# A change to a kernel

A Trainium2 kernel in Tile for eight cores. Each change is traced through the code before it is run; then its result is given, and at the end why.

## The inputs

From the reference program:

~~~python
kernel_name = 'mk_conv_attn_hybrid_d2_conv_nhwc128_90e233'
def setup_float32(seed: int = 0):
    np.random.seed(seed)
    _w = jnp.asarray
    def _rec_inputs():
        import jax
        import jax.numpy as jnp
        _gk = jax.random.key(0)
        x = -0.0005207 + 1.001 * jax.random.normal(jax.random.fold_in(_gk, 1), (4, 32, 128, 128), jnp.float32)
        return x
    x = _rec_inputs()
    def _L0_conv_setup():
        import jax, jax.numpy as jnp
        import numpy as np
        R = 2
        key = jax.random.key(0)
        k1, k2 = jax.random.split(key)
        x = jax.random.normal(k1, (4, 32, 128, 128), dtype=jnp.float32)
        gamma = jax.random.normal(k2, (1,), dtype=jnp.float32)
        return {'x': x, 'gamma': gamma}
    _L0_conv_all = _L0_conv_setup()
    _L0_conv_in = {k: v for k, v in _L0_conv_all.items() if k in ('gamma', )}
    del _L0_conv_all
    def _L1_attn_setup():
        import jax, jax.numpy as jnp
        import numpy as np
        B, N, D = (8, 8192, 128)
        H, KQ = (8, 64)
        key = jax.random.key(0)
        k1, k2, k3, k4 = jax.random.split(key, 4)
        std = 0.02
        x = jax.random.normal(k1, (B, N, D), dtype=jnp.float32)
        Wk = jax.random.normal(k2, (H, KQ, D), dtype=jnp.float32) * std
        Wq = jax.random.normal(k3, (H, KQ, D), dtype=jnp.float32) * std
        Wv = jax.random.normal(k4, (H, D, D), dtype=jnp.float32) * std
        return {'x': x, 'Wk': Wk, 'Wq': Wq, 'Wv': Wv}
    _L1_attn_all = _L1_attn_setup()
    _L1_attn_in = {k: v for k, v in _L1_attn_all.items() if k in ('Wk', 'Wq', 'Wv', )}
    del _L1_attn_all
    def _L1_ffn_setup():
        import jax, jax.numpy as jnp
        import numpy as np
        B, N, D, C, E, K = (8, 8192, 128, 128, 8, 2)
        key = jax.random.key(0)
        k0, k1, k2 = jax.random.split(key, 3)
        x = jax.random.normal(k0, (B, N, D), dtype=jnp.float32)
        router_w = jax.random.normal(k1, (D, E), dtype=jnp.float32) * 0.05
        router_b = jnp.zeros((E,), dtype=jnp.float32)
        expert_w = jax.random.normal(k2, (E, D, C), dtype=jnp.float32) * (1.0 / np.sqrt(D))
        expert_b = jnp.zeros((E, C), dtype=jnp.float32)
        return {'x': x, 'router_w': router_w, 'router_b': router_b, 'expert_w': expert_w, 'expert_b': expert_b}
    _L1_ffn_all = _L1_ffn_setup()
    _L1_ffn_in = {k: v for k, v in _L1_ffn_all.items() if k in ('router_w', 'router_b', 'expert_w', 'expert_b', )}
    del _L1_ffn_all
    return {
        "x": x,
        "L0_conv_gamma": _L0_conv_in["gamma"],
        "L1_attn_Wk": _L1_attn_in["Wk"],
        "L1_attn_Wq": _L1_attn_in["Wq"],
        "L1_attn_Wv": _L1_attn_in["Wv"],
        "L1_ffn_router_w": _L1_ffn_in["router_w"],
        "L1_ffn_router_b": _L1_ffn_in["router_b"],
        "L1_ffn_expert_w": _L1_ffn_in["expert_w"],
        "L1_ffn_expert_b": _L1_ffn_in["expert_b"],
    }
def setup_inputs():
    return {k: jnp.asarray(v).astype(jnp.bfloat16) for k, v in setup_float32(0).items()}
~~~

## The kernel

This version passes the check below.

~~~python
from concourse import mybir, bass
from concourse.masks import make_identity
from concourse.replica_groups import get_cc_xor_peer_info
ACT = mybir.ActivationFunctionType
ALU = mybir.AluOpType
AX = mybir.AxisListType
ET = mybir.EngineType
f32 = mybir.dt.float32
bf16 = mybir.dt.bfloat16
N_ARMS = 512
CHUNKS = [(0, 4), (4, 4), (8, 4), (12, 2), (14, 2)]
def input_shard_spec():
    return {"x": (("core_a", "core_b"), None, "hbm", None)}
def peer(arm, xor):
    return get_cc_xor_peer_info(arm.logical, xor, node_id_4=arm.node_id_4)
def kernel(tc, ins, outs):
    nc = tc.nc
    out = outs[0]
    x = ins["x"]
    with (
        tc.manual_schedule(engines={ET.PE, ET.Activation, ET.DVE, ET.SP, ET.Pool}),
        tc.sbuf_pool(name="sb", bufs=1) as sb,
        tc.sbuf_pool(name="wk", bufs=4) as wk,
    ):
        T = sb.tile([128, 16, 128], bf16, name="T")
        xs = x[0].rearrange("c (hb k) w -> hb c (k w)", hb=4)
        Tf = T[:].rearrange("p k w -> p (k w)")
        for j in range(4):
            (nc.sync, nc.scalar)[j % 2].dma_start(out=Tf[:, j * 512:j * 512 + 512], in_=xs[:, :, j * 512:j * 512 + 512])
        nc.scalar.preload_act_table_set("natural_log_exp_and_others")
        gam = sb.tile([128, 1], bf16, name="gam")
        wq = sb.tile([128, 4, 128], bf16, name="wq")
        wk_ = sb.tile([128, 4, 128], bf16, name="wk_")
        wv = sb.tile([128, 8, 128], bf16, name="wv")
        we = sb.tile([128, 8, 128], bf16, name="we")
        wr = sb.tile([128, 8], bf16, name="wr")
        rb = sb.tile([128, 8], bf16, name="rb")
        kb = sb.tile([32, 4, 128], bf16, name="kb")
        xres = sb.tile([128, 2, 8, 128], bf16, name="xres")
        ident = sb.tile([128, 128], bf16, name="ident")
        make_identity(nc, ident[:])
        nc.gpsimd.memset(kb[:], 0.0)
        qT = sb.tile([128, 16, 130], bf16, name="qT")
        qTp = sb.tile([128, 16, 130], bf16, name="qTp")
        qn = sb.tile([128, 16, 128], bf16, name="qn")
        qnp = sb.tile([128, 16, 128], bf16, name="qnp")
        nc.gpsimd.memset(qT[:, :, 128:130], 1.0)
        onesb = sb.tile([128, 1], bf16, name="onesb")
        nc.vector.memset(onesb[:], 1.0)
        mone = sb.tile([128, 1], f32, name="mone")
        nc.vector.memset(mone[:], -1.0)
        epsc = sb.tile([128, 1], f32, name="epsc")
        nc.vector.memset(epsc[:], 1e-5)
        cmat = sb.tile([128, 128], bf16, name="cmat")
        gamf = sb.tile([128, 1], f32, name="gamf")
        rbf = sb.tile([128, 8], f32, name="rbf")
        def late_loads():
            nc.sync.dma_start(out=gam[:], in_=ins["L0_conv_gamma"][:].unsqueeze(0).broadcast_to([128, 1]))
            nc.sync.dma_start(out=wq[:], in_=ins["L1_attn_Wq"][:].rearrange("(j a) k d -> (a k) j d", a=2))
            nc.sync.dma_start(out=wk_[:], in_=ins["L1_attn_Wk"][:].rearrange("(j a) k d -> (a k) j d", a=2))
            nc.sync.dma_start(out=wv[:], in_=ins["L1_attn_Wv"][:].rearrange("h e d -> e h d"))
            nc.sync.dma_start(out=we[:], in_=ins["L1_ffn_expert_w"][:].rearrange("e d c -> d e c"))
            nc.sync.dma_start(out=wr[:], in_=ins["L1_ffn_router_w"][:, :])
            nc.sync.dma_start(out=rb[:], in_=ins["L1_ffn_router_b"][:].unsqueeze(0).broadcast_to([128, 8]))
            for k in range(4):
                nc.sync.dma_start(out=kb[k * 8:(k + 1) * 8, k, :], in_=ins["L1_ffn_expert_b"][:, :])
            xr = x[0].rearrange("c (e f h r) w -> e f r c h w", e=2, f=2, r=2)
            for e in range(2):
                for f in range(2):
                    for r in range(2):
                        p0 = f * 64 + r * 32
                        nc.sync.dma_start(out=xres[p0:p0 + 32, e], in_=xr[e, f, r])
        Mpeer = sb.tile([128, 128], bf16, name="Mpeer")
        every = sb.tile([128, 8, 16, 128], bf16, name="every")
        Mb = sb.tile([128, 128], bf16, name="Mb")
        T1p = sb.tile([128, 8, 4, 256], bf16, name="T1p")
        mine = sb.tile([128, 16, 128], bf16, name="mine")
        x1 = sb.tile([128, 2, 8, 128], bf16, name="x1")
        x1s = sb.tile([128, 2, 8, 128], bf16, name="x1s")
        x1sT = sb.tile([128, 2048], bf16, name="x1sT")
        idv = ident[:].rearrange("p (f r c) -> p f r c", f=2, r=2)
        def tokcols(t, e, h):
            return t.rearrange("p (h r e f c) -> p h e f r c", h=2, r=2, e=2, f=2, c=32)[:, h, e]
        with tc.collective(
            replica_groups=[list(range(8))],
            shared_outs=[qnp[:], qTp[:], Mpeer[:], T1p[:], every[:]],
            sems=4 + len(CHUNKS),
        ) as cc:
            st = sb.tile([128, 6, 16], f32, name="st")
            mv = sb.tile([128, 16], f32, name="mv")
            dm = sb.tile([128, 16], f32, name="dm")
            rstd = sb.tile([128, 16], f32, name="rstd")
            def gv(t, A, h):
                if A == 0:
                    return t.rearrange("p (e a g) -> p a e g", e=2, a=2)[:, 0]
                return t.rearrange("p (e a q h) -> p a h e q", e=2, a=2, q=2)[:, 1, h]
            def slots(A, h, xp):
                r = []
                for q in range(2):
                    for e in range(2):
                        for g in ((0, 1) if A == 0 else (h,)):
                            src = None
                            if xp is not None:
                                src = xp[q][:, e, g, :] if A == 0 else xp[h, q][:, e, :]
                            r.append((e, 4 * A + 2 * q + g, src))
                return r
            def ln_stats(A, h, xp):
                for e, s, src in slots(A, h, xp):
                    nc.vector.bn_stats(st[:, :, e * 8 + s], src)
            def ln_agg(A, h):
                mvv, dmv = gv(mv[:], A, h), gv(dm[:], A, h)
                nc.vector.tensor_tensor(dmv, gv(st[:, 1], A, h), gv(st[:, 4], A, h), ALU.subtract)
                nc.vector.tensor_tensor(mvv, gv(st[:, 2], A, h), gv(st[:, 5], A, h), ALU.add)
                nc.vector.tensor_tensor(dmv, dmv, dmv, ALU.mult)
                nc.vector.scalar_tensor_tensor(mvv, dmv, 32.0, mvv, ALU.mult, ALU.add)
            def ln_rstd(A, h):
                mvv = gv(mv[:], A, h)
                nc.scalar.activation(mvv, mvv, ACT.Ln, scale=1.0 / 128, bias=epsc[:])
                nc.scalar.activation(gv(rstd[:], A, h), mvv, ACT.Exp, scale=-0.5)
            def ln_apply(A, h, xp, n_act):
                sl = slots(A, h, xp)
                for i, (e, s, src) in enumerate(sl):
                    if src is None:
                        src = x1[:, e, s, :]
                    r = rstd[:, e * 8 + s:e * 8 + s + 1]
                    if i < len(sl) - n_act:
                        nc.vector.tensor_scalar(x1s[:, e, s, :], src, r, None, ALU.mult)
                    else:
                        nc.scalar.activation(x1s[:, e, s, :], src, ACT.Copy, scale=r)
            def xt_pe(A, tp):
                for q in range(2):
                    for e in range(2):
                        for h in range(2):
                            nc.tensor.transpose(tokcols(tp[:, q * 512:(q + 1) * 512], e, h), x1s[:, e, 4 * A + 2 * q + h, :], ident[:])
            with (
                tc.sbuf_pool(name="sa", bufs=1) as sa,
                tc.sbuf_pool(name="sp", bufs=4) as sp,
                tc.psum_pool(name="pa", bufs=4) as pa,
            ):
                pS_ctx = tc.psum_pool(name="pS", bufs=2)
                pS = pS_ctx.__enter__()
                def bank(name, dt=f32):
                    return pa.tile([128, 512 if dt == f32 else 1024], dt, name=name, tag="a")
                Tv = T[:].rearrange("p (q h r) (w s) -> p q r s h w", q=4, h=2, r=2, s=2)
                d2 = sb.tile([128, 16], f32, name="d2")
                ri = sb.tile([128, 16], f32, name="ri")
                qs = sa.tile([128, 16, 128], bf16, name="qs")
                tps, tns = {}, {}
                def pos_pe(q):
                    tp = bank(f"tp{q}", bf16)
                    for rr in range(4):
                        for h in range(2):
                            nc.tensor.transpose(tp[h * 64:(h + 1) * 64, rr * 128:(rr + 1) * 128],
                                                Tv[:, q, rr % 2, rr // 2, h], ident[:])
                    tps[q] = tp
                def pos_evac(q):
                    nc.vector.tensor_copy(qT[:, q * 4:q * 4 + 4, 0:128].rearrange("p b (r c) -> p b r c", r=4),
                                          tps[q][:, 0:512].rearrange("p (r b c) -> p b r c", r=4, b=4))
                def pos_sq(q, act):
                    for b in range(4):
                        t = q * 4 + b
                        jk = sp.tile([128, 128], bf16, name=f"jk{t}", tag="jk")
                        if b % 2 == 0 or not act:
                            nc.vector.tensor_tensor_reduce(out=jk[:], in0=qT[:, t, 0:128], in1=qT[:, t, 0:128], op0=ALU.mult,
                                                           op1=ALU.add, scale=1.0, scalar=0.0, accum_out=d2[:, t:t + 1])
                        else:
                            nc.scalar.activation(jk[:], qT[:, t, 0:128], ACT.Square, accum_out=d2[:, t:t + 1])
                def pos_ri(q):
                    g = slice(q * 4, q * 4 + 4)
                    nc.scalar.activation(ri[:, g], d2[:, g], ACT.Ln)
                    nc.scalar.activation(ri[:, g], ri[:, g], ACT.Exp, scale=-0.5)
                def pos_scale(q, act):
                    for b in range(4):
                        t = q * 4 + b
                        if b % 2 == 0 or not act:
                            nc.vector.tensor_scalar(qs[:, t, :], qT[:, t, 0:128], ri[:, t:t + 1], None, ALU.mult)
                        else:
                            nc.scalar.activation(qs[:, t, :], qT[:, t, 0:128], ACT.Copy, scale=ri[:, t:t + 1])
                def pos_tn(q):
                    tn = bank(f"tn{q}", bf16)
                    for b in range(4):
                        nc.tensor.transpose(tn[:, b * 128:(b + 1) * 128], qs[:, q * 4 + b, :], ident[:])
                    tns[q] = tn
                def pos_out(q, act=False):
                    dst = qn[:, q * 4:q * 4 + 4, :].rearrange("p a b -> p (a b)")
                    if act:
                        nc.scalar.copy(dst, tns[q][:, 0:512])
                    else:
                        nc.vector.tensor_copy(dst, tns[q][:, 0:512])
                for q in range(4):
                    pos_pe(q)
                pos_evac(0)
                pos_sq(0, True)
                pos_evac(1)
                pos_ri(0)
                pos_sq(1, True)
                pos_scale(0, True)
                pos_tn(0)
                pos_ri(1)
                pos_scale(1, True)
                pos_out(0)
                pos_tn(1)
                pos_out(1)
                pos_evac(2)
                pos_evac(3)
                late_loads()
                own = [0, 1, 2, 3, 8, 4, 9, 5, 10, 6, 11, 7, 12, 13, 14, 15]
                halves = [[("o", t) for t in own] + [("p", t) for t in range(8, 16)] + [("p", t) for t in range(8)],
                          [("o", t) for t in range(8, 16)] + [("p", t) for t in range(8, 16)]]
                steps = [(A, k) for A in range(2) for k in halves[A]]
                Ss = {}
                qB = qn[:, 8:16, :].rearrange("p a (i x) -> p i a x", i=4)
                T1o = sa.tile([128, 8, 4, 256], bf16, name="T1o")
                T1x = sa.tile([128, 8, 4, 256], bf16, name="T1x")
                PBo = sa.tile([128, 8, 4, 256], bf16, name="PBo")
                PBp = sa.tile([128, 8, 4, 256], bf16, name="PBp")
                def score(i):
                    A, (src, t) = steps[i]
                    Sp = pS.tile([128, 1024], f32, name=f"S{i}", tag="S")
                    kt = qn[:, t, :] if src == "o" else qnp[:, t, :]
                    for j in range(2):
                        if A == 0:
                            rhs = qn[:, j * 4:j * 4 + 4, :].rearrange("p a b -> p (a b)")
                        else:
                            rhs = qB[:, 2 * j:2 * j + 2]
                        nc.tensor.matmul(Sp[:, j * 512:(j + 1) * 512], kt, rhs, start=True, stop=True)
                    Ss[i] = Sp
                def mirror(PT, src, a):
                    T1 = T1o if src == "o" else T1x
                    dst = T1[:].rearrange("p b j (a x) -> p a (b j) x", a=8)[:, a]
                    nc.vector.transpose(out=dst, in_=PT[:].rearrange("p (m y) -> p m y", y=32))
                def spread(T1, PB):
                    for i in range(4):
                        for j in range(4):
                            nc.sync.dma_start(out=PB[j * 32:(j + 1) * 32, :, i, :], in_=T1[i * 32:(i + 1) * 32, :, j, :])
                def exchange_p():
                    for arm in tc.SwitchCoreId([ET.Pool], n=N_ARMS):
                        p = peer(arm, 1)
                        cc.remote_dma(T1p[:], T1x[:], remote_sem=cc.sems[3], pid=p.peer_pid,
                                      routing_id=p.peer_routing_id, dma_engine_mask=p.peer_dma_mask)
                    cc.wait_inc(cc.sems[3], 16, acquire=[T1p[:]])
                    spread(T1p, PBp)
                def exchange():
                    for arm in tc.SwitchCoreId([ET.Pool], n=N_ARMS):
                        p = peer(arm, 1)
                        cc.remote_dma(qnp[:], qn[:], remote_sem=cc.sems[0], pid=p.peer_pid,
                                      routing_id=p.peer_routing_id, dma_engine_mask=p.peer_dma_mask)
                        cc.remote_dma(qTp[:], qT[:], remote_sem=cc.sems[1], pid=p.peer_pid,
                                      routing_id=p.peer_routing_id, dma_engine_mask=p.peer_dma_mask)
                    cc.wait_inc(cc.sems[0], 16, acquire=[qnp[:]])
                    cc.wait_inc(cc.sems[1], 16, acquire=[qTp[:]])
                Wd = {}
                def center(w, n):
                    s = sb.tile([128, n], f32, name=f"cs_{w.name}")
                    nc.vector.tensor_reduce(s[:], w[:], AX.X, ALU.add)
                    nc.vector.tensor_scalar(s[:], s[:], 1.0 / 128, None, ALU.mult)
                    o = sb.tile([128, n, 128], bf16, name=f"c_{w.name}")
                    nc.vector.tensor_tensor(o[:], w[:], s[:].unsqueeze(2).broadcast_to([128, n, 128]), ALU.subtract)
                    return o
                AT = sb.tile([128, 8, 128], bf16, name="AT")
                WvT = sb.tile([128, 1024], bf16, name="WvT")
                Wc = sb.tile([128, 1024], bf16, name="Wc")
                Rx = sb.tile([128, 9], bf16, name="Rx")
                def w_center():
                    nc.vector.tensor_scalar(cmat[:], ident[:], -1.0 / 128, None, ALU.add)
                    nc.vector.tensor_copy(gamf[:], gam[:])
                    nc.vector.tensor_copy(rbf[:], rb[:])
                    Wd["q"], Wd["k"], Wd["v"] = center(wq, 4), center(wk_, 4), center(wv, 8)
                def w_at(h2):
                    ps = bank(f"at{h2}")
                    for i in range(4):
                        pr = slice(64 * h2, 64 * h2 + 64)
                        nc.tensor.matmul(ps[:, i * 128:(i + 1) * 128], Wd["k"][pr, i, :], Wd["q"][pr, i, :], start=True, stop=True)
                    nc.vector.tensor_copy(AT[:, h2 * 4:h2 * 4 + 4, :].rearrange("p a b -> p (a b)"), ps[:])
                def w_vt():
                    ps = bank("wvt", bf16)
                    for h in range(8):
                        nc.tensor.transpose(ps[:, h * 128:(h + 1) * 128], Wd["v"][:, h, :], ident[:])
                    nc.vector.tensor_copy(WvT[:], ps[:])
                def w_c(j):
                    ps = bank(f"wc{j}")
                    nc.tensor.matmul(ps[:], cmat[:], we[:].rearrange("p e c -> p (e c)")[:, j * 512:(j + 1) * 512], start=True, stop=True)
                    nc.vector.tensor_copy(Wc[:, j * 512:(j + 1) * 512], ps[:])
                def w_r():
                    ps = bank("wr_")
                    nc.tensor.matmul(ps[:, 0:8], cmat[:], wr[:], start=True, stop=True)
                    nc.vector.tensor_copy(Rx[:, 0:8], ps[:, 0:8])
                    nc.vector.tensor_copy(Rx[:, 8:9], onesb[:])
                xqs = {}
                def post_scale(A, banks):
                    w = 3 - A
                    if A not in xqs:
                        xqs[A] = (sb.tile([128, 8, 128], bf16, name=f"xq{A}"), sb.tile([128, 8], f32, name=f"rc{A}"))
                    xq, rc = xqs[A]
                    av = [a[:, 0:390].rearrange("p (a b) -> p a b", b=130) for a in accs[A]]
                    us = [(j, slice(w * j, min(w * j + w, 8)), min(w, 8 - w * j)) for j in banks]
                    for j, u, n in us:
                        nc.vector.reciprocal(rc[:, u], av[j][:, 0:n, 128])
                    u = slice(us[0][1].start, us[-1][1].stop)
                    nc.vector.tensor_scalar(rc[:, u], rc[:, u], gamf[:], None, ALU.mult)
                    for j, u, n in us:
                        nc.vector.tensor_tensor(xq[:, u, :], av[j][:, 0:n, 0:128],
                                                rc[:, u].unsqueeze(2).broadcast_to([128, n, 128]), ALU.mult)
                def post_a(xp):
                    for q in range(2):
                        nc.tensor.matmul(xp[q], ident[:], xres[:, :, 2 * q:2 * q + 2, :], start=True, stop=False)
                    for q in range(2):
                        for hq in range(4):
                            f = hq % 2
                            for s_ in range(2):
                                o = xp[q][f * 64:f * 64 + 64, hq // 2].rearrange("p h (w s) -> p s (h w)", s=2)[:, s_]
                                nc.tensor.matmul(o, xqs[0][0][:, q * 4 + hq, s_ * 64:s_ * 64 + 64], ident[:],
                                                 start=False, stop=(hq >= 2 and s_ == 1))
                def post_b_res(xp, h):
                    for q in range(2):
                        nc.tensor.matmul(xp[h, q], ident[:], xres[:, :, 4 + 2 * q + h, :], start=(h == 1 or q == 0), stop=False)
                def post_b(xp, i):
                    h, v = i // 2, i % 2
                    idx = ident[:].rearrange("p (e f x) -> p f e x", e=2, f=2)
                    for q in range(2):
                        for f in range(2):
                            for s_ in range(2):
                                o = xp[h, q][f * 64:f * 64 + 64].rearrange("p e (v x s) -> p v s e x", v=2, s=2)[:, v, s_]
                                nc.tensor.matmul(o, xqs[1][0][:, 2 * i + q, s_ * 64:s_ * 64 + 64], idx[:, f],
                                                 start=False, stop=(v == 1 and s_ == 1 and (q == 1 or h == 1)))
                fill = {
                    0: [lambda: pos_sq(2, False), lambda: pos_ri(2)],
                    1: [lambda: pos_scale(2, False), lambda: pos_sq(3, False), lambda: pos_ri(3)],
                    2: [lambda: pos_tn(2), lambda: pos_out(2), lambda: pos_scale(3, False)],
                    4: [lambda: pos_tn(3), lambda: pos_out(3), exchange],
                    18: [lambda: spread(T1o, PBo)],
                    24: [exchange_p, w_center],
                    27: [lambda: w_c(0)], 28: [lambda: w_c(1), w_r], 29: [lambda: w_at(0)], 30: [lambda: w_at(1), w_vt],
                }
                accs = {}
                score(0)
                score(1)
                def av_mm(A, u, lhsT, V, first, last):
                    w = 3 - A
                    nc.tensor.matmul(accs[A][u // w][:, (u % w) * 130:(u % w) * 130 + 129], lhsT, V,
                                     start=(first and u % w == 0), stop=(last and (u % w == w - 1 or u == 7)))
                def vals(src, t):
                    return qT[:, t, 0:129] if src == "o" else qTp[:, t, 0:129]
                for i, (A, (src, t)) in enumerate(steps):
                    first = i in (0, 32)
                    if first:
                        accs[A] = [bank(f"av{A}_{j}") for j in range(3 + A)]
                    PT = sp.tile([128, 1024], bf16, name=f"PT{i}", tag="PT", bufs=6)
                    nc.scalar.activation(PT[:], Ss.pop(i)[:], ACT.Exp, bias=mone[:])
                    if A == 0 and t >= 8:
                        mirror(PT, src, t - 8)
                    for fn in fill.get(i, []):
                        fn()
                    if i + 2 < len(steps):
                        score(i + 2)
                    for u in range(8):
                        av_mm(A, u, PT[:, u * 128:(u + 1) * 128], vals(src, t), first, i == 31)
                    if i == 31:
                        post_scale(0, (0, 1, 2))
                def mirrored(i):
                    for src, PB in (("o", PBo), ("p", PBp)):
                        for t in range(8):
                            for v in range(2):
                                av_mm(1, 2 * i + v, PB[:, t, i, v * 128:(v + 1) * 128], vals(src, t), False, src == "p" and t == 7)
                pS_ctx.__exit__(None, None, None)
                with tc.psum_pool(name="pX", bufs=4) as pX:
                    def xbank(name):
                        return pX.tile([128, 512], f32, name=name, tag="x")
                    def v4(t):
                        return t[:].rearrange("p (e h w) -> p e h w", e=2, h=2)
                    xpA = [v4(xbank(f"xpA{q}")) for q in range(2)]
                    mirrored(0)
                    post_a(xpA)
                    for q in range(2):
                        nc.scalar.copy(x1[:, :, 2 * q:2 * q + 2, :], xpA[q])
                    post_scale(1, (0,))
                    ln_stats(0, 0, xpA)
                    ln_agg(0, 0)
                    ln_rstd(0, 0)
                    mirrored(1)
                    post_scale(1, (1,))
                    ln_apply(0, 0, None, 0)
                    b0 = v4(xbank("xpB0"))
                    xpB = {(0, q): b0[:, q] for q in range(2)}
                    post_b_res(xpB, 0)
                    post_b(xpB, 0)
                    for q in range(2):
                        xpB[1, q] = v4(xbank(f"xpB1{q}"))[:, 0]
                    G = xbank("G")
                    def gram(A, h):
                        sl = slots(A, h, None)
                        for n, (e, sg, _) in enumerate(sl):
                            t = x1s[:, e, sg, :]
                            nc.tensor.matmul(G[:, 0:128], t, t, start=(A == 0 and n == 0), stop=(A == 1 and h == 1 and n == 3))
                    def post_evac(h):
                        for q in range(2):
                            nc.scalar.copy(x1[:, :, 4 + 2 * q + h, :], xpB[h, q])
                    mirrored(2)
                    post_b(xpB, 1)
                    post_scale(1, (2,))
                    ln_stats(1, 0, xpB)
                    ln_agg(1, 0)
                    ln_rstd(1, 0)
                    ln_apply(1, 0, xpB, 4)
                    post_b_res(xpB, 1)
                    post_b(xpB, 2)
                    mirrored(3)
                    post_scale(1, (3,))
                    gram(0, 0)
                    gram(1, 0)
                    post_b(xpB, 3)
                    ln_stats(1, 1, xpB)
                    ln_agg(1, 1)
                    post_evac(0)
                    ln_rstd(1, 1)
                    ln_apply(1, 1, xpB, 2)
                    gram(1, 1)
                    Gb = sb.tile([128, 128], bf16, name="Gb")
                    nc.vector.tensor_copy(Gb[:], G[:, 0:128])
                    post_evac(1)
            with (
                tc.sbuf_pool(name="sq", bufs=1) as sq,
                tc.psum_pool(name="pk", bufs=2) as pk,
                tc.psum_pool(name="py", bufs=4) as py,
                tc.psum_pool(name="po", bufs=2) as po,
            ):
                def small(name, dt=f32):
                    return pk.tile([128, 512 if dt == f32 else 1024], dt, name=name, tag="k")
                def ybank(name):
                    return py.tile([128, 512], f32, name=name, tag="y")
                Ub = sq.tile([128, 1024], bf16, name="Ub")
                xtA = small("xtA", bf16)
                xt_pe(0, xtA)
                for j in range(2):
                    ps = ybank(f"U{j}")
                    nc.tensor.matmul(ps[:], Gb[:], WvT[:, j * 512:(j + 1) * 512], start=True, stop=True)
                    if j == 0:
                        nc.vector.tensor_copy(Ub[:, 0:512], ps[:])
                    else:
                        nc.scalar.copy(Ub[:, 512:1024], ps[:])
                xtB = small("xtB", bf16)
                xt_pe(1, xtB)
                for q in range(2):
                    nc.scalar.copy(x1sT[:, q * 512:(q + 1) * 512], xtA[:, q * 512:(q + 1) * 512])
                Mp = small("Mp")
                for h in range(8):
                    nc.tensor.matmul(Mp[:, 0:128], AT[:, (h % 2) * 4 + h // 2, :], Ub[:, h * 128:(h + 1) * 128], start=(h == 0), stop=(h == 7))
                nc.vector.tensor_copy(Mb[:], Mp[:, 0:128])
                for arm in tc.SwitchCoreId([ET.Pool], n=N_ARMS):
                    p = peer(arm, 1)
                    cc.remote_dma(Mpeer[:], Mb[:], remote_sem=cc.sems[2], pid=p.peer_pid,
                                  routing_id=p.peer_routing_id, dma_engine_mask=p.peer_dma_mask)
                cc.wait_inc(cc.sems[2], 16, acquire=[Mpeer[:]])
                nc.vector.tensor_copy(x1sT[:, 1024:1536], xtB[:, 0:512])
                nc.vector.tensor_copy(x1sT[:, 1536:2048], xtB[:, 512:1024])
                t2T = sq.tile([128, 16, 128], bf16, name="t2T")
                sqT = sq.tile([128, 16, 128], bf16, name="sqT")
                tps = []
                for j in range(4):
                    A, q = j // 2, j % 2
                    tp = ybank(f"t2p{j}")
                    tps.append(tp)
                    n = 0
                    for e in range(2):
                        for h in range(2):
                            nc.tensor.matmul(tokcols(tp[:], e, h), x1[:, e, 4 * A + 2 * q + h, :], idv, start=(n == 0), stop=False)
                            n += 1
                for j in range(4):
                    nc.tensor.matmul(tps[j][:], Mb[:], x1sT[:, j * 512:(j + 1) * 512], start=False, stop=False)
                RP = small("RP")
                RPv = RP[:, 0:160].rearrange("p (k s) -> p k s", s=10)
                for j in range(4):
                    nc.tensor.matmul(tps[j][:], Mpeer[:], x1sT[:, j * 512:(j + 1) * 512], start=False, stop=True)
                for j in range(4):
                    d = t2T[:, j * 4:j * 4 + 4, :].rearrange("p a b -> p (a b)")
                    dq = sqT[:, j * 4:j * 4 + 4, :].rearrange("p a b -> p (a b)")
                    if j % 2 == 0:
                        nc.vector.tensor_copy(d, tps[j][:])
                        nc.vector.tensor_tensor(dq, d, d, ALU.mult)
                    else:
                        nc.scalar.copy(d, tps[j][:])
                        nc.scalar.activation(dq, tps[j][:], ACT.Square)
                m2 = sb.tile([128, 16], f32, name="m2")
                r2 = sb.tile([128, 16], f32, name="r2")
                top = sb.tile([128, 16], f32, name="top")
                rr2 = sb.tile([128, 16], f32, name="rr2")
                lg = sb.tile([128, 16, 8], f32, name="lg")
                ex = sb.tile([128, 16, 8], f32, name="ex")
                l2 = sb.tile([128, 16, 8], f32, name="l2")
                ww = sb.tile([128, 16, 8], f32, name="ww")
                wb = sb.tile([128, 16, 8], bf16, name="wb")
                def router_mm(H):
                    for k in range(8 * H, 8 * H + 8):
                        nc.tensor.matmul(RPv[:, k, 0:9], t2T[:, k, :], Rx[:], start=True, stop=True)
                        nc.tensor.matmul(RPv[:, k, 9:10], sqT[:, k, :], onesb[:], start=True, stop=True)
                def router(H):
                    ks = slice(8 * H, 8 * H + 8)
                    R, m, r, tp_, q_ = RPv[:, ks, :], m2[:, ks], r2[:, ks], top[:, ks], rr2[:, ks]
                    l, e, z, w = lg[:, ks, :], ex[:, ks, :], l2[:, ks, :], ww[:, ks, :]
                    def b8(t):
                        return t.unsqueeze(2).broadcast_to([128, 8, 8])
                    tt = nc.vector.tensor_tensor
                    yield lambda: nc.scalar.activation(m, R[:, :, 8], ACT.Square, scale=128.0 ** -0.5)
                    yield lambda: tt(m, R[:, :, 9], m, ALU.subtract)
                    yield lambda: nc.vector.tensor_scalar(m, m, 0.0, None, ALU.max)
                    def rs():
                        nc.scalar.activation(m, m, ACT.Ln, scale=1.0 / 128, bias=epsc[:])
                        nc.scalar.activation(r, m, ACT.Exp, scale=-0.5)
                    yield rs
                    yield lambda: tt(l, R[:, :, 0:8], b8(r), ALU.mult)
                    yield lambda: tt(l, l, rbf[:].unsqueeze(1).broadcast_to([128, 8, 8]), ALU.add)
                    yield lambda: nc.vector.tensor_reduce(tp_, l, AX.X, ALU.max)
                    yield lambda: tt(z, l, b8(tp_), ALU.is_ge)
                    def ex_():
                        tt(e, l, b8(tp_), ALU.subtract)
                        nc.scalar.activation(e, e, ACT.Exp)
                    yield lambda: nc.vector.scalar_tensor_tensor(z, z, -3e38, l, ALU.mult, ALU.add)
                    yield ex_
                    yield lambda: nc.vector.tensor_reduce(q_, z, AX.X, ALU.max)
                    yield lambda: tt(z, l, b8(q_), ALU.is_ge)
                    yield lambda: tt(e, e, z, ALU.mult)
                    yield lambda: nc.vector.tensor_reduce(tp_, e, AX.X, ALU.add)
                    yield lambda: tt(z, e, b8(r), ALU.mult)
                    yield lambda: nc.vector.reciprocal(tp_, tp_)
                    yield lambda: tt(w, z, b8(tp_), ALU.mult)
                def router_b():
                    nc.vector.tensor_tensor(wb[:], ex[:], top[:].unsqueeze(2).broadcast_to([128, 16, 8]), ALU.mult)
                wT = sb.tile([32, 4, 128], bf16, name="wT")
                def bias_prep():
                    wt_ps = small("wtp", bf16)
                    for j in range(4):
                        nc.tensor.transpose(wt_ps[0:32, j * 128:(j + 1) * 128], wb[:, j * 4:j * 4 + 4, :].rearrange("p a b -> p (a b)"), ident[:])
                    nc.vector.tensor_copy(wT[:].rearrange("p a b -> p (a b)"), wt_ps[0:32, 0:512])
                Ys, prs, ops = {}, {}, {}
                def ymm(k):
                    Ys[k] = []
                    for j in range(2):
                        y = ybank(f"y{k}_{j}")
                        nc.tensor.matmul(y[:], t2T[:, k, :], Wc[:, j * 512:(j + 1) * 512], start=True, stop=True)
                        Ys[k].append(y)
                NEV = 3
                ysb = sq.tile([128, NEV, 1024], bf16, name="ysb")
                def yevac(k, j):
                    nc.scalar.copy(ysb[:, k, j * 512:(j + 1) * 512], Ys[k][j][:])
                def prod(k):
                    pr = wk.tile([128, 1024], bf16, name=f"pr{k}", tag="pr")
                    y0, y1 = Ys.pop(k)
                    prs[k] = pr
                    def io(e):
                        c = slice(e * 128, (e + 1) * 128)
                        if k < NEV:
                            src = ysb[:, k, c]
                        else:
                            src = (y0, y1)[e // 4][:, (e % 4) * 128:(e % 4 + 1) * 128]
                        return pr[:, c], src, ww[:, k, e:e + 1]
                    if k < NEV:
                        for e in range(8):
                            d, s, w = io(e)
                            if e < 4:
                                nc.vector.tensor_scalar(d, s, w, None, ALU.mult)
                            elif e < 6:
                                nc.scalar.activation(d, s, ACT.Copy, scale=w)
                            else:
                                nc.gpsimd.tensor_scalar(d, s, w, None, ALU.mult)
                        return
                    nc.vector.tensor_tensor(
                        pr[:, 0:512].rearrange("p (e c) -> p e c", e=4), y0[:].rearrange("p (e c) -> p e c", e=4),
                        ww[:, k, 0:4].unsqueeze(2).broadcast_to([128, 4, 128]), ALU.mult)
                    for e in range(5, 8):
                        d, s, w = io(e)
                        nc.scalar.activation(d, s, ACT.Copy, scale=w)
                    _, s, w = io(4)
                    nc.vector.scalar_tensor_tensor(pr[:, 0:128], s, w, pr[:, 0:128], ALU.mult, ALU.add)
                def red(k, op, j, last):
                    o = op[:, j * 128:(j + 1) * 128]
                    nc.tensor.matmul(o, t2T[:, k, :], ident[:], start=(k == 0), stop=False)
                    for e in range(8):
                        if e != 4 or k < NEV:
                            nc.tensor.matmul(o, ident[:], prs[k][:, e * 128:(e + 1) * 128], start=False, stop=(last and e == 7))
                router_mm(0)
                ymm(0)
                router_mm(1)
                ymm(1)
                g0, g1 = list(router(0)), list(router(1))
                lag = 3
                ev = {7: (0, 0), 8: (0, 1), 11: (1, 0), 13: (1, 1), 14: (2, 0), 15: (2, 1)}
                for i in range(len(g0) + lag):
                    if i < len(g0):
                        g0[i]()
                    if i >= lag:
                        g1[i - lag]()
                    if i in ev:
                        yevac(*ev[i])
                        if ev[i][1] == 1:
                            ymm(ev[i][0] + 2)
                prod(0)
                router_b()
                bias_prep()
                def store(eng, k0, kn, ranks):
                    for r in ranks:
                        src = mine if r == 0 else every[:, r]
                        dst = out[r // 2].rearrange("c (s b k) w -> s b c (k w)", s=2, b=4)[r % 2]
                        eng.dma_start(out=dst[:, :, k0 * 128:(k0 + kn) * 128],
                                      in_=src[:, k0:k0 + kn, :].rearrange("p a b -> p (a b)"))
                def stores(engine, eng, k0, kn, ranks):
                    for arm in tc.SwitchCoreId([engine], n=N_ARMS):
                        if arm.logical % 8 == 0:
                            store(eng, k0, kn, ranks)
                for ci, (k0, kn) in enumerate(CHUNKS):
                    op = po.tile([128, 512], f32, name=f"op{ci}", tag="o")
                    def bias():
                        nc.tensor.matmul(op[:, 0:kn * 128], wT[:, k0 // 4, :], kb[:, k0 % 4:k0 % 4 + kn, :].rearrange("p a b -> p (a b)"),
                                         start=(ci > 0), stop=(ci == 0))
                    if ci > 0:
                        bias()
                    for k in range(k0, k0 + kn):
                        if k + 1 < 16:
                            prod(k + 1)
                        red(k, op, k - k0, ci > 0 and k == k0 + kn - 1)
                        if 5 <= k + 3 < 16:
                            ymm(k + 3)
                    if ci == 0:
                        bias()
                    nc.scalar.copy(mine[:, k0:k0 + kn, :].rearrange("p a b -> p (a b)"), op[:, 0:kn * 128])
                    for arm in tc.SwitchCoreId([ET.Pool], n=N_ARMS):
                        r = arm.logical % 8
                        if r:
                            p = peer(arm, r)
                            cc.remote_dma(every[:, r, k0:k0 + kn, :], mine[:, k0:k0 + kn, :], remote_sem=cc.sems[4 + ci],
                                          pid=p.peer_pid, routing_id=p.peer_routing_id, dma_engine_mask=p.peer_dma_mask)
                        else:
                            cnt = 0
                            for q in range(1, 8):
                                cnt += bin(get_cc_xor_peer_info(arm.logical ^ q, q, node_id_4=arm.node_id_4).peer_dma_mask).count("1")
                            cc.wait_inc(cc.sems[4 + ci], cnt, acquire=[every[:, :, k0:k0 + kn, :]])
                    stores(ET.SP, nc.sync, k0, kn, range(5))
                    stores(ET.Pool, nc.gpsimd, k0, kn, range(5, 8))
~~~

## The check

Each version is built for the chip and then run in the instruction-level simulator with its race detector on. The run must end, and the outputs must be finite and agree with the reference within bounds. A version can fail by a data race, a semaphore race, a deadlock, NaN or inf, wrong values, a read of memory that it has not written, or a refusal by the build. The simulator fills memory that was never written with NaN and refuses most reads of bytes that still belong to an earlier tile. Tile gives a tile its slot at its first write; tiles of one tag take their slots in the order in which the code first writes them, while other ready work may be reordered; a deadlock over slots is found when the kernel is built. The race detector takes semaphore waits and drains, with what follows from them, as order. Queue order serves between TensorE's matmuls and transposes, except in the row-tile case below; on another engine it does not order a compute instruction's write after an earlier compute instruction's read, whatever the distance. It also counts as data races, when nothing orders them, two engines on one PSUM bank and 32-partition quadrant, reads included; two matmuls from different row tiles of one tiling mode into one bank and quadrant; and two Pool instructions in which different Q7 cores both read or both write the same 16 partitions, the cores being counted from each operand's start partition. A wait on an engine's compute instruction covers its earlier compute instructions. Most reads of SBUF or PSUM bytes last written under another tensor's name are refused, padding included.

## Change 1, to the kernel above

~~~diff
--- before.py
+++ after.py
@@ -106,6 +106,8 @@
                 return r
             def ln_stats(A, h, xp):
                 for e, s, src in slots(A, h, xp):
+                    if src is None:
+                        src = x1[:, e, s, :]
                     nc.vector.bn_stats(st[:, :, e * 8 + s], src)
             def ln_agg(A, h):
                 mvv, dmv = gv(mv[:], A, h), gv(dm[:], A, h)
@@ -288,7 +290,7 @@
                     nc.vector.tensor_copy(Rx[:, 8:9], onesb[:])
                 xqs = {}
                 def post_scale(A, banks):
-                    w = 3 - A
+                    w = 3
                     if A not in xqs:
                         xqs[A] = (sb.tile([128, 8, 128], bf16, name=f"xq{A}"), sb.tile([128, 8], f32, name=f"rc{A}"))
                     xq, rc = xqs[A]
@@ -301,16 +303,17 @@
                     for j, u, n in us:
                         nc.vector.tensor_tensor(xq[:, u, :], av[j][:, 0:n, 0:128],
                                                 rc[:, u].unsqueeze(2).broadcast_to([128, n, 128]), ALU.mult)
-                def post_a(xp):
-                    for q in range(2):
-                        nc.tensor.matmul(xp[q], ident[:], xres[:, :, 2 * q:2 * q + 2, :], start=True, stop=False)
-                    for q in range(2):
-                        for hq in range(4):
-                            f = hq % 2
-                            for s_ in range(2):
-                                o = xp[q][f * 64:f * 64 + 64, hq // 2].rearrange("p h (w s) -> p s (h w)", s=2)[:, s_]
-                                nc.tensor.matmul(o, xqs[0][0][:, q * 4 + hq, s_ * 64:s_ * 64 + 64], ident[:],
-                                                 start=False, stop=(hq >= 2 and s_ == 1))
+                def post_a(q):
+                    t = bank(f"xpA{q}")
+                    xp = t[:].rearrange("p (e h w) -> p e h w", e=2, h=2)
+                    nc.tensor.matmul(xp, ident[:], xres[:, :, 2 * q:2 * q + 2, :], start=True, stop=False)
+                    for hq in range(4):
+                        f = hq % 2
+                        for s_ in range(2):
+                            o = xp[f * 64:f * 64 + 64, hq // 2].rearrange("p h (w s) -> p s (h w)", s=2)[:, s_]
+                            nc.tensor.matmul(o, xqs[0][0][:, q * 4 + hq, s_ * 64:s_ * 64 + 64], ident[:],
+                                             start=False, stop=(hq >= 2 and s_ == 1))
+                    nc.vector.tensor_copy(x1[:, :, 2 * q:2 * q + 2, :], xp)
                 def post_b_res(xp, h):
                     for q in range(2):
                         nc.tensor.matmul(xp[h, q], ident[:], xres[:, :, 4 + 2 * q + h, :], start=(h == 1 or q == 0), stop=False)
@@ -329,14 +332,19 @@
                     2: [lambda: pos_tn(2), lambda: pos_out(2), lambda: pos_scale(3, False)],
                     4: [lambda: pos_tn(3), lambda: pos_out(3), exchange],
                     18: [lambda: spread(T1o, PBo)],
-                    24: [exchange_p, w_center],
-                    27: [lambda: w_c(0)], 28: [lambda: w_c(1), w_r], 29: [lambda: w_at(0)], 30: [lambda: w_at(1), w_vt],
+                    24: [exchange_p],
+                    33: [w_center],
+                    35: [lambda: w_c(0)], 36: [lambda: w_c(1)], 37: [w_r], 38: [lambda: w_at(0)], 39: [lambda: w_at(1)], 40: [w_vt],
+                    41: [lambda: post_a(0)],
+                    42: [lambda: post_a(1)],
+                    43: [lambda: ln_stats(0, 0, None), lambda: ln_agg(0, 0)],
+                    46: [lambda: ln_rstd(0, 0), lambda: ln_apply(0, 0, None, 0)],
                 }
                 accs = {}
                 score(0)
                 score(1)
                 def av_mm(A, u, lhsT, V, first, last):
-                    w = 3 - A
+                    w = 3
                     nc.tensor.matmul(accs[A][u // w][:, (u % w) * 130:(u % w) * 130 + 129], lhsT, V,
                                      start=(first and u % w == 0), stop=(last and (u % w == w - 1 or u == 7)))
                 def vals(src, t):
@@ -344,7 +352,7 @@
                 for i, (A, (src, t)) in enumerate(steps):
                     first = i in (0, 32)
                     if first:
-                        accs[A] = [bank(f"av{A}_{j}") for j in range(3 + A)]
+                        accs[A] = [bank(f"av{A}_{j}") for j in range(3)]
                     PT = sp.tile([128, 1024], bf16, name=f"PT{i}", tag="PT", bufs=6)
                     nc.scalar.activation(PT[:], Ss.pop(i)[:], ACT.Exp, bias=mone[:])
                     if A == 0 and t >= 8:
@@ -357,33 +365,19 @@
                         av_mm(A, u, PT[:, u * 128:(u + 1) * 128], vals(src, t), first, i == 31)
                     if i == 31:
                         post_scale(0, (0, 1, 2))
-                def mirrored(i):
+                def mirrored(us):
                     for src, PB in (("o", PBo), ("p", PBp)):
                         for t in range(8):
-                            for v in range(2):
-                                av_mm(1, 2 * i + v, PB[:, t, i, v * 128:(v + 1) * 128], vals(src, t), False, src == "p" and t == 7)
+                            for u in us:
+                                av_mm(1, u, PB[:, t, u // 2, (u % 2) * 128:(u % 2 + 1) * 128], vals(src, t), False, src == "p" and t == 7)
                 pS_ctx.__exit__(None, None, None)
                 with tc.psum_pool(name="pX", bufs=4) as pX:
                     def xbank(name):
                         return pX.tile([128, 512], f32, name=name, tag="x")
                     def v4(t):
                         return t[:].rearrange("p (e h w) -> p e h w", e=2, h=2)
-                    xpA = [v4(xbank(f"xpA{q}")) for q in range(2)]
-                    mirrored(0)
-                    post_a(xpA)
-                    for q in range(2):
-                        nc.scalar.copy(x1[:, :, 2 * q:2 * q + 2, :], xpA[q])
-                    post_scale(1, (0,))
-                    ln_stats(0, 0, xpA)
-                    ln_agg(0, 0)
-                    ln_rstd(0, 0)
-                    mirrored(1)
-                    post_scale(1, (1,))
-                    ln_apply(0, 0, None, 0)
                     b0 = v4(xbank("xpB0"))
                     xpB = {(0, q): b0[:, q] for q in range(2)}
-                    post_b_res(xpB, 0)
-                    post_b(xpB, 0)
                     for q in range(2):
                         xpB[1, q] = v4(xbank(f"xpB1{q}"))[:, 0]
                     G = xbank("G")
@@ -395,18 +389,23 @@
                     def post_evac(h):
                         for q in range(2):
                             nc.scalar.copy(x1[:, :, 4 + 2 * q + h, :], xpB[h, q])
-                    mirrored(2)
+                    mirrored((0, 1, 2))
+                    post_scale(1, (0,))
+                    mirrored((3, 4, 5))
+                    post_b_res(xpB, 0)
+                    post_b_res(xpB, 1)
+                    post_b(xpB, 0)
+                    post_scale(1, (1,))
+                    gram(0, 0)
+                    mirrored((6,))
                     post_b(xpB, 1)
-                    post_scale(1, (2,))
+                    post_b(xpB, 2)
                     ln_stats(1, 0, xpB)
                     ln_agg(1, 0)
                     ln_rstd(1, 0)
                     ln_apply(1, 0, xpB, 4)
-                    post_b_res(xpB, 1)
-                    post_b(xpB, 2)
-                    mirrored(3)
-                    post_scale(1, (3,))
-                    gram(0, 0)
+                    mirrored((7,))
+                    post_scale(1, (2,))
                     gram(1, 0)
                     post_b(xpB, 3)
                     ln_stats(1, 1, xpB)
~~~

### Trace

1. The hunks in order.
 - `ln_stats`: a `None` source now becomes `x1[:, e, s, :]`, which is SBUF bf16.
 - `post_scale`: `w = 3` for both A, touching the accumulator bank map of tag "a".
 - `post_a(q)`: takes its own `bank(f"xpA{q}")` in tag "a" and evacuates to `x1` on the Vector engine.
 - `fill`: step 24 keeps only `exchange_p`. `w_center` goes to 33, the weight products to 35–40, `post_a` to 41–42, and LN work to 43 and 46.
 - `av_mm`: `w = 3`; `accs[A]` is three banks for both A.
 - `mirrored(us)`: iterates over listed units.
 - Tail: `xpA0/1` leave pool `pX`, and the sequence of `mirrored`, `post_scale`, `post_b`, `gram` is rearranged.

2. `ln_stats` with `None`. For A=0, h=0 the slots have s = 2q+g, so 0..3 for both e. `post_a(q)` writes `x1[:, :, 2*q:2*q+2, :]`, so q=0 covers s 0,1 and q=1 covers s 2,3, at steps 41 and 42. The read comes at 43, on the same tile names. Each input is 128 bf16 elements and the output is six values in `st`, as before. The statistics now see bf16-rounded data, the same data that `ln_apply(0, 0, None, 0)` scales, so the numerical shift is of rounding size. Every byte has a writer ahead of its reader.

3. Bank map for A=1. With w=3, u=0..7 falls in banks 0,0,0,1,1,1,2,2, at columns 0, 130, 260. The last column is 260+129 = 389, below 512. `start=(first and u % w == 0)` fires at u=0,3,6 on step 32, once per bank. The Trainium skill's PSUM page says such a start clears the written bits of the whole bank; u=1,2 then find clear bits and overwrite, and u=3 belongs to another bank. The order u=0,1,2 on the in-order TensorE keeps that right. Three banks with 2 KiB each fit.

4. Slots of tag "a" (4). Does moving weight work into the A=1 half overbook them? Before step 32 the three `av0` tiles are live and one slot is free (last holder `tn3`, evacuated at step 4). At 32 the three `av1` tiles are first written: one can take the free slot and the others take those of `av0`, whose last reads are in `post_scale(0, ...)` at 31. One slot remains for `wc0`, `wc1`, `wr_`, `at0`, `at1`, `wvt`, `xpA0`, `xpA1` in turn, each evacuated by a Vector copy inside its own function. For its slot, each new tile waits only on accesses earlier in code order. No cycle forms.

5. `w_center` from 24 to 33. What does it write?
 `nc.vector.tensor_scalar(cmat[:], ident[:], -1.0 / 128, ...)`, `nc.vector.tensor_copy(gamf[:], gam[:])`, `nc.vector.tensor_copy(rbf[:], rb[:])`, and the three centred weights.
 - `cmat`: read in `w_c` at 35 and `w_r` at 37, after 33.
 - `Wd`: read in `w_at` at 38, 39 and `w_vt` at 40, after 33.
 - `rbf`: read in the router, far later.
 - `gamf`: read in `post_scale` by `nc.vector.tensor_scalar(rc[:, u], rc[:, u], gamf[:], None, ALU.mult)`.

6. When is `gamf` first read? The loop has `if i == 31: post_scale(0, (0, 1, 2))`. That is step 31, while the write is in the fill of step 33. Does another line write `gamf`? Its only other appearance is the allocation `gamf = sb.tile([128, 1], f32, name="gamf")`; `late_loads` fills `gam`, the bf16 source, not `gamf`. No memset covers it. Could reordering bring the write forward? Both instructions are on the Vector engine, the read is traced first, and a dependency tracked from the trace makes the later write wait for the read, not the reverse. Under `manual_schedule` with DVE among its engines, the written order should stand in any case.

7. Consequence by hand. At i=31, `rc` for xq0 holds the reciprocal of the denominators in units 0..7, three banks. It is then multiplied by a [128,1] operand that nothing has written. In the simulator those bytes are NaN. If the NaN were let through, it would enter all of `xq0`, then `post_a`, `x1`, and the output. Before the change, the writer at step 24 preceded step 31; the removal from 24 takes that away.

8. `post_a` legality. The identity matmul with `start=True` covers the whole 512-column bank and all 128 partitions; the later writes use outputs of 64 partitions at 0 or 64 with `start=False`, K=128, so there is one row tile. The Vector copy from PSUM to bf16 SBUF has one PSUM input. `xqs[0]` exists since step 31. Structurally sound.

9. Tail order. `mirrored((0,1,2))` completes bank 0 with its stop at u=2, t=7, source "p"; `post_scale(1,(0,))` gives units 0..2; `post_b(xpB, 0)` uses 0 and 1. Bank 1 gives 3..5; `post_b` 1 and 2 use 2,3 and 4,5. `mirrored((6,))` issues no stop, and `mirrored((7,))` closes bank 2; `post_scale(1,(2,))` then gives 6,7 for `post_b(xpB, 3)`. Each unit is scaled before use.

10. Pool `pX`. First writes are `xpB0` in `post_b_res(xpB, 0)`, then `xpB10`, `xpB11` in `post_b_res(xpB, 1)`, then `G` in `gram(0, 0)`: four tiles for four slots. `x1s` for `gram(0,0)` was made at 46. The index `PB[:, t, u // 2, (u % 2) * 128 ...]` gives the same blocks as `2*i+v` did. Nothing breaks here.

11. Weighing. Bank arithmetic, slots and the new tail close. The moved `w_center` leaves `gamf` read at step 31 with its only write at step 33, on every schedule and every core. The forecast is a failure by reading unwritten memory; NaN in the output would be only its later effect.

Verdict before the run: it reads memory that it has not written, or goes out of bounds (chance of passing: 3 in 100).

### Result

The version read memory that it had not written, or went out of bounds.

~~~text
concourse.bass_interp.WorkerFailure: Worker process crashed during simulation: 1 (exit code 1), 2 (exit code 1), 3 (exit code 1), 4 (exit code 1), 5 (exit code 1), 6 (exit code 1), 7 (exit code 1), 8 (exit code 1)
Worker 1 raised RuntimeError: Attempt to read data for sbuf tensor gamf_135 (id: 25) accessed memory that's uninitialized
(The other workers' errors are in this exception's `raised`, and on stderr.)
~~~

## Trying a fix

Step 6 found this fault. The message's `gamf_135` (id 25) is the `gamf` that all eight workers read in `post_scale` at 31 before `w_center` writes it at 33. Only its copy need return to 24; `cmat`, `rbf` and `Wd` are first read after 33.

~~~diff
--- before.py
+++ after.py
@@ -266,5 +266,4 @@
                 def w_center():
                     nc.vector.tensor_scalar(cmat[:], ident[:], -1.0 / 128, None, ALU.add)
-                    nc.vector.tensor_copy(gamf[:], gam[:])
                     nc.vector.tensor_copy(rbf[:], rb[:])
                     Wd["q"], Wd["k"], Wd["v"] = center(wq, 4), center(wk_, 4), center(wv, 8)
@@ -333,5 +332,5 @@
                     4: [lambda: pos_tn(3), lambda: pos_out(3), exchange],
                     18: [lambda: spread(T1o, PBo)],
-                    24: [exchange_p],
+                    24: [exchange_p, lambda: nc.vector.tensor_copy(gamf[:], gam[:])],
                     33: [w_center],
                     35: [lambda: w_c(0)], 36: [lambda: w_c(1)], 37: [w_r], 38: [lambda: w_at(0)], 39: [lambda: w_at(1)], 40: [w_vt],
~~~

The copy at 24 comes after `late_loads` fills `gam` and before both halves' `post_scale` calls, so `gamf` is written before every read. It adds no tile and no new wait cycle: the load of `gam` depends on nothing later. The first fault hid the later fills and the tail; recounted, three accumulator banks leave one slot of tag "a" in turn, and each unit is scaled before use. A hidden fault there is the remaining risk. Chance of passing: 88 in 100.

The patched version passed the check.

The pass confirms that every read of `gamf` now has a writer ahead of it and that the new fills and tail hold in the simulator; the patched version was not run on a chip. The patch cures the fault. It gives up only the move of one copy, which returns to fill 24 on the Vector engine; the rest of `w_center` stays at 33.

## Why change 1 failed

The rule, for most reads and for this one on the Vector engine, is that the bytes read must be written before they are read. It comes from the check. Before the change, the whole of `w_center` stood in fill 24, ahead of the call under `if i == 31`, and that order protected the read. A chip would be harmed too (not run): by the code, every `xq0` value would be scaled by leftover SBUF bytes instead of gamma.

The trace in hindsight. The forecast was right, by the right cause. Step 6 decided it. Step 3 has one false count: "The last column is 260+129 = 389". A width of 129 from 260 ends at column 388, with 389 as the exclusive end; the bank conclusion stands. The failing result came after the build, which had already tested the slots of steps 4 and 10, but it does not by itself test the later steps in the simulator; the patched version keeps the new tail, three-bank accumulators and slot use unchanged and passes, so the closures of steps 3, 4, 9 and 10 hold in the simulator.

To carry over. When a helper that bundles several writes is moved to a later loop step, list every tile that it writes and find each tile's first reader, including readers called outside the step table such as the `if i == 31` line.
